# Retention scan, gated recurrence and quantised gated feed-forward over sequence tiles

A Trainium2 kernel in raw Bass, and a series of changes to it. Each change is traced through the code, then its result is given.

The sequence is cut into 32 tiles of 8 steps by 16 batch rows, and every engine runs the same software pipeline of phases from -3 to 34, with the middle phases in a `Fori` unrolled by four. In a middle phase several tiles are in flight: one is normalised and scanned, one is gated, one runs the eight recurrent steps, and older ones pass through the quantised feed-forward and are stored. The tensor engine builds the recurrent sums in `z_bank`, the scalar engine applies `Tanh`, and the vector and Pool engines form the split products `kept_hi` and `kept_lo`. The feed-forward weights are summed, scaled, rounded, clamped and cast in pieces during the first phases. All order between engines and DMA queues comes from explicit semaphores, with `after` turning a tile number into a count.

## The inputs

The reference program's inputs, by name, type and shape:

~~~text
x: float32 [16, 256, 256]
ctx_1024: float32 [16, 256, 256]
L0_xattn_Wi: float32 [256, 256]
L0_xattn_bi: float32 [256]
L0_xattn_Wg: float32 [256, 256]
L0_xattn_bg: float32 [256]
L0_xattn_A: float32 [256, 256]
L0_xattn_Bm: float32 [256, 256]
L0_xattn_Wo: float32 [256, 256]
L0_xattn_bo: float32 [256]
L0_xattn_decay: float32 [1, 16, 1]
L0_ffn_w_gate: float32 [1024, 256]
L0_ffn_w_up: float32 [1024, 256]
L0_ffn_w_down: float32 [256, 1024]
~~~

## The kernel

This version passes the check below.

~~~python
from contextlib import ExitStack
import concourse.bass as bass
from concourse import mybir
F32 = mybir.dt.float32
BF16 = mybir.dt.bfloat16
F16 = mybir.dt.float16
ALU = mybir.AluOpType
ACT = mybir.ActivationFunctionType
AX = mybir.AxisListType
P = 128
BATCH, SEQ, DIM, INNER = 16, 256, 256, 1024
STEPS = P // BATCH
TILES = SEQ // STEPS
KB = DIM // P
JB = INNER // P
HALF = INNER // 2
QUARTER = INNER // 4
LAST = STEPS - 1
LN_EPS = 1e-5
CLIP = 1e-5
QMAX = 127.0
KEPT_UNIT = 4096.0
A_PARTS = 3
SILU_PARTS = ((0,), (1,), (2, 3))
MAX_PARTS = ((0,), (1,), (2, 3))
MAGIC = 12582912.0
F16_MAGIC = 1536.0
F16_BITS = 0x6600
MAGIC_16 = MAGIC + F16_BITS
DOWN_BLOCKS = ((), (), (0,), (), (1, 2, 3, 4, 5, 6, 7))
KEPT_ON_VECTOR = 3
UNROLLED = 4
SUM_AT = ((-1, 4), (-1, 6), (0, 0), (0, 2), (0, 5), (0, 6))
TOTAL_AT = ((0, 0), (0, 3), (0, 7))
QUANTISE_AT = ((0, 2), (0, 3), (0, 6), (0, 7), (1, 1), (1, 3))
CAST_AT = ((0, 4), (0, 7), (1, 0), (1, 2), (1, 4), (1, 7))
FIRST_PHASE, FIRST_STEADY, FIRST_DRAINING, END_PHASE = -3, 5, TILES - 3, TILES + 3
def gated_recurrence_ffn(nc, x, ctx_t, wi, bi, wg, bg, a, bm, wo, bo, decay, w_gate, w_up, w_down, out):
    with ExitStack() as stack:
        def sb(name, shape, dt=F32):
            return stack.enter_context(nc.sbuf_tensor(name, shape, dt))
        def pair(name, shape, dt=F32):
            return [sb(f"{name}{n}", shape, dt) for n in range(2)]
        def bank(name, dt=F32):
            return stack.enter_context(nc.psum_tensor(name, [P, 2048 // (4 if dt == F32 else 2)], dt))
        def sem(name):
            return stack.enter_context(nc.semaphore(name))
        def sems(name, n):
            return [sem(f"{name}{k}") for k in range(n)]
        wi_sb, wg_sb, a_sb, bm_sb, wo_sb = (sb(n, [P, KB, DIM]) for n in ("wi_sb", "wg_sb", "a_sb", "bm_sb", "wo_sb"))
        bi_sb, bg_sb, decay_sb = (sb(n, [P, KB]) for n in ("bi_sb", "bg_sb", "decay_sb"))
        bo_sb = sb("bo_sb", [P, DIM])
        a_part = [sb(f"a_part{n}", [P, KB, DIM], BF16) for n in range(A_PARTS)]
        a_rest = [sb(f"a_rest{n}", [P, KB, DIM]) for n in range(A_PARTS)]
        w_f32 = [sb(f"w_f32_{m}", [P, 2 * INNER]) for m in range(3)]
        w_q = [sb(f"w_q_{m}", [P, 2 * INNER], BF16) for m in range(3)]
        wgate_q, wup_q = (w_q[m][:, :].rearrange("p (k n) -> p k n", k=KB) for m in range(2))
        wdown_q = w_q[2][:, :].rearrange("p (j n) -> p j n", j=JB)
        abs_junk = sb("abs_junk", [P, INNER])
        w_abs_sum = sb("w_abs_sum", [P, 2 * 3])
        w_total, w_mean, w_scale = (sb(n, [P, 3]) for n in ("w_total", "w_mean", "w_scale"))
        ident = sb("ident", [P, P])
        ident_f16 = sb("ident_f16", [P, P], F16)
        minus_half, eps = sb("minus_half", [P, 1]), sb("eps", [P, 1])
        ones = sb("ones", [P, DIM])
        decay_mask = sb("decay_mask", [P, KB, BATCH, STEPS + 1])
        x_in = pair("x_in", [P, DIM])
        ctx_in = pair("ctx_in", [P, KB, BATCH, STEPS])
        scan_in = sb("scan_in", [P, KB, BATCH, STEPS + 1])
        r_run = sb("r_run", [P, KB, BATCH, STEPS + 1])
        stats1, mv1, var1, rstd1 = sb("stats1", [P, 6]), sb("mv1", [P, 2]), sb("var1", [P, 1]), sb("rstd1", [P, 1])
        xn = sb("xn", [P, DIM])
        ret = sb("ret", [P, KB, STEPS, BATCH])
        inp = sb("inp", [P, KB, P])
        gate = sb("gate", [P, KB, STEPS, BATCH])
        scaled_gate = pair("scaled_gate", [P, KB, STEPS, BATCH])
        cand = sb("cand", [P, KB, P])
        kept = sb("kept", [P, KB, BATCH])
        kept_hi, kept_lo = sb("kept_hi", [P, KB, BATCH], F16), sb("kept_lo", [P, KB, BATCH], F16)
        state = pair("state", [P, KB, STEPS, BATCH])
        x_res = pair("x_res", [P, DIM])
        x2 = pair("x2", [P, DIM])
        stats_seen = sb("stats_seen", [P, 1])
        stats2, mv2, var2, rstd2 = sb("stats2", [P, 6]), sb("mv2", [P, 2]), sb("var2", [P, 1]), sb("rstd2", [P, 1])
        y = sb("y", [P, DIM])
        y_max, y_step, y_scale = sb("y_max", [P, 1]), sb("y_step", [P, 1]), sb("y_scale", [P, 1])
        y_round = sb("y_round", [P, DIM])
        yq_t = sb("yq_t", [P, KB, P], BF16)
        gu_step = pair("gu_step", [P, 2])
        sig = sb("sig", [P, INNER])
        h = sb("h", [P, INNER])
        h_max = sb("h_max", [P, len(MAX_PARTS)])
        h_top, h_clip, h_inv, h_scale = (sb(n, [P, 1]) for n in ("h_top", "h_clip", "h_inv", "h_scale"))
        d_step = pair("d_step", [P, 1])
        h_round = sb("h_round", [P, INNER])
        hq_t = sb("hq_t", [P, JB, P], BF16)
        x_out = pair("x_out", [P, DIM])
        z_bank = [bank(f"z_bank{n}") for n in range(2)]
        front, down_bank = bank("front"), bank("down_bank")
        g_bank, u_bank = [bank(f"g_bank{n}") for n in range(2)], [bank(f"u_bank{n}") for n in range(2)]
        z = [zb[:, 0:DIM].rearrange("p (k t b) -> p k t b", k=KB, b=BATCH) for zb in z_bank]
        xn_t = front[:, 0:DIM].rearrange("p (k t b) -> p k t b", k=KB, b=BATCH)
        inp_ps = front[:, DIM:2 * DIM].rearrange("p (k n) -> p k n", k=KB)
        gate_ps = front[:, 0:DIM].rearrange("p (k n) -> p k n", k=KB)
        h_t = front[:, :].bitcast(F16).rearrange("p (j n) -> p j n", j=JB)
        wo_ps = [zb[:, DIM:2 * DIM] for zb in z_bank]
        y_t = g_bank[0][:, :].bitcast(F16)[:, 0:DIM].rearrange("p (k n) -> p k n", k=KB)
        down_ps = down_bank[:, 0:DIM]
        def w_half(matrices, m, half):
            return matrices[m][:, half * INNER:(half + 1) * INNER]
        def low_half(rounded):
            return rounded[:, :].bitcast(F16).rearrange("p (n two) -> p n two", two=2)[:, :, 0]
        attn_w = sems("attn_w", 5)
        decay_loaded, small_w = sem("decay_loaded"), sem("small_w")
        ffn_w = sems("ffn_w", 3)
        x_loaded, ctx_loaded, res_loaded, stored = (sems(n, 2) for n in ("x_loaded", "ctx_loaded", "res_loaded", "stored"))
        pool_const, ident_zero, ident_done, mask_zero, mask_done, state_zero = (
            sem(n) for n in ("pool_const", "ident_zero", "ident_done", "mask_zero", "mask_done", "state_zero"))
        a_scaled, a_part_done, a_rest_done = sem("a_scaled"), sem("a_part_done"), sem("a_rest_done")
        w_summed, w_totalled, w_joined, w_meaned, w_scaled, w_rounded, w_clamped, w_ready = (
            sem(n) for n in ("w_summed", "w_totalled", "w_joined", "w_meaned", "w_scaled", "w_rounded", "w_clamped", "w_ready"))
        squared, carried, scanned = sem("squared"), sem("carried"), sem("scanned")
        stats1_done, mv1_done, var1_done, rstd1_done, xn_done = (
            sem(n) for n in ("stats1_done", "mv1_done", "var1_done", "rstd1_done", "xn_done"))
        xn_t_done, ret_done, wi_done, inp_done, wg_done, gate_done, scaled_gate_done, cand_done, bm_done, ac_done = (
            sem(n) for n in ("xn_t_done", "ret_done", "wi_done", "inp_done", "wg_done", "gate_done", "scaled_gate_done", "cand_done", "bm_done", "ac_done"))
        hi_done, kept_done, lo_done, z_done, state_done = (
            sems(n, STEPS) for n in ("hi_done", "kept_done", "lo_done", "z_done", "state_done"))
        bo_added, wo_done, x2_done, stats2_done, mv2_done, var2_done, rstd2_done = (
            sem(n) for n in ("bo_added", "wo_done", "x2_done", "stats2_done", "mv2_done", "var2_done", "rstd2_done"))
        y_done, y_max_done, y_step_done, y_scale_done, gu_step_done, y_round_done, y_t_done, yq_t_done = (
            sem(n) for n in ("y_done", "y_max_done", "y_step_done", "y_scale_done", "gu_step_done", "y_round_done",
                             "y_t_done", "yq_t_done"))
        g_done, u_done, sig_done = (sems(n, 2) for n in ("g_done", "u_done", "sig_done"))
        silu_done = sems("silu_done", len(SILU_PARTS))
        h_max_done = sems("h_max_done", len(MAX_PARTS))
        up_done = sems("up_done", 4)
        h_top_done, h_clip_done, h_inv_done, h_scale_done, d_step_done, h_round_done = (
            sem(n) for n in ("h_top_done", "h_clip_done", "h_inv_done", "h_scale_done", "d_step_done", "h_round_done"))
        h_t_done, hq_t_done, down_done, x2_copied, out_done = (
            sem(n) for n in ("h_t_done", "hq_t_done", "down_done", "x2_copied", "out_done"))
        def active(tile):
            base, off = tile
            return not isinstance(base, int) or 0 <= base + off < TILES
        def after(eng, semaphore, tile, back_by=0):
            base, off = tile
            count = base + (off + 1 - back_by)
            if isinstance(count, int):
                count = min(count, TILES)
            if not isinstance(count, int) or count > 0:
                eng.wait_ge(semaphore, count)
        def after_dma(eng, pair_of_sems, tile, back_by=0):
            base, off = tile
            off -= back_by
            count = base * 8 + ((off - off % 2) * 8 + 16)
            if not isinstance(count, int) or count > 0:
                eng.wait_ge(pair_of_sems[off % 2], count)
        def phases(eng, phase):
            for p in range(FIRST_PHASE, FIRST_STEADY):
                phase(0, p)
            with eng.Fori(FIRST_STEADY + 1, FIRST_DRAINING - UNROLLED + 2, UNROLLED) as i:
                for n in range(UNROLLED):
                    phase(i, n - 1)
            for p in range(FIRST_DRAINING, END_PHASE):
                phase(0, p)
        def state_before(eng, tile, s):
            b = tile[1] % 2
            if s == 0:
                after(eng, state_done[LAST], tile, 1)
                return state[1 - b][:, :, LAST, :]
            after(eng, state_done[s - 1], tile)
            return state[b][:, :, s - 1, :]
        def kept_parts(eng, ops, tile, s):
            ops.tensor_tensor(kept[:, :, :], state_before(eng, tile, s), scaled_gate[tile[1] % 2][:, :, s, :],
                              ALU.mult).then_inc(kept_done[s], 1)
            after(eng, kept_done[s], tile)
            after(eng, hi_done[s], tile)
            ops.tensor_tensor(kept_lo[:, :, :], kept[:, :, :], kept_hi[:, :, :], ALU.subtract).then_inc(lo_done[s], 1)
        block = stack.enter_context(nc.Block())
        @block.sync
        def _(sp):
            def load_front(tile):
                base, off = tile
                b = off % 2
                after(sp, xn_done, tile, 2)
                sp.dma_start(x_in[b][:, :], x[base + off, :, :]).then_inc(x_loaded[b], 16)
                after(sp, squared, tile, 2)
                sp.dma_start(ctx_in[b][:, :, :, :].rearrange("p k b t -> p (k b t)"),
                             ctx_t[base + off, :, :]).then_inc(ctx_loaded[b], 16)
            def phase(base, off):
                early, now, stored_tile = (base, off + 3), (base, off), (base, off - 3)
                if active(early):
                    load_front(early)
                if isinstance(base, int) and off == FIRST_PHASE:
                    sp.dma_start(decay_sb[:, :], decay).then_inc(decay_loaded, 16)
                if isinstance(base, int) and off == FIRST_PHASE + 2:
                    for m, src in enumerate((w_gate, w_up, w_down)):
                        sp.dma_start(w_f32[m][:, :], src).then_inc(ffn_w[m], 16)
                if isinstance(base, int) and off == FIRST_PHASE + 1:
                    sp.dma_start(bi_sb[:, :], bi).then_inc(small_w, 16)
                    sp.dma_start(bg_sb[:, :], bg).then_inc(small_w, 16)
                    sp.dma_start(bo_sb[:, :], bo.to_broadcast([P, DIM])).then_inc(small_w, 16)
                if active(now):
                    after(sp, x2_done, now, 2)
                    sp.dma_start(x_res[off % 2][:, :], x[base + off, :, :]).then_inc(res_loaded[off % 2], 16)
                if active(stored_tile):
                    after(sp, out_done, stored_tile)
                    sp.dma_start(out[base + (off - 3), :, :], x_out[(off - 3) % 2][:, :]).then_inc(
                        stored[(off - 3) % 2], 16)
            phases(sp, phase)
            for b in range(2):
                sp.wait_ge(stored[b], 16 * TILES // 2)
        @block.gpsimd
        def _(pool):
            nc.gpsimd.memset(minus_half[:, :], -0.5)
            nc.gpsimd.memset(eps[:, :], LN_EPS)
            nc.gpsimd.memset(ones[:, :], 1.0).then_inc(pool_const, 1)
            nc.gpsimd.memset(ident[:, :], 0.0).then_inc(ident_zero, 1)
            pool.wait_ge(ident_zero, 1)
            nc.gpsimd.affine_select(out=ident[:, :], in_=ident[:, :], compare_op=ALU.not_equal, fill=1.0, base=0,
                                    pattern=[[-1, P]], channel_multiplier=1).then_inc(ident_zero, 1)
            pool.wait_ge(ident_zero, 2)
            nc.gpsimd.tensor_copy(ident_f16[:, :], ident[:, :]).then_inc(ident_done, 1)
            pool.wait_ge(pool_const, 1)
            def reciprocal_root(rstd, var, mv, mv_ready, var_ready, rstd_ready, norm_read, tile):
                after(pool, mv_ready, tile)
                after(pool, norm_read, tile, 1)
                nc.gpsimd.tensor_tensor(var[:, :], mv[:, 1:2], eps[:, :], ALU.add).then_inc(var_ready, 1)
                after(pool, var_ready, tile)
                nc.gpsimd.tensor_tensor(rstd[:, :], var[:, :], minus_half[:, :], ALU.pow).then_inc(rstd_ready, 1)
            def phase(base, off):
                b = off % 2
                norm_tile, now, back_tile, h_tile = (base, off + 3), (base, off), (base, off - 1), (base, off - 2)
                for s in range(STEPS):
                    if s == KEPT_ON_VECTOR and active(back_tile):
                        reciprocal_root(rstd2, var2, mv2, mv2_done, var2_done, rstd2_done, y_done, back_tile)
                    if active(now) and s != KEPT_ON_VECTOR:
                        if s == 0:
                            after(pool, scaled_gate_done, now)
                        kept_parts(pool, nc.gpsimd, now, s)
                    if s == 4 and active(h_tile):
                        after(pool, x2_done, h_tile)
                        after_dma(pool, stored, h_tile, 2)
                        nc.gpsimd.tensor_tensor(x_out[b][:, :], x2[b][:, :], ones[:, :], ALU.mult).then_inc(x2_copied, 1)
                    if s == 6 and active(norm_tile):
                        reciprocal_root(rstd1, var1, mv1, mv1_done, var1_done, rstd1_done, xn_done, norm_tile)
                    if s == 7 and active(now):
                        after_dma(pool, res_loaded, now)
                        if isinstance(base, int) and off == 0:
                            pool.wait_ge(small_w, 48)
                        nc.gpsimd.tensor_tensor(x_res[b][:, :], x_res[b][:, :], bo_sb[:, :],
                                                ALU.add).then_inc(bo_added, 1)
            phases(pool, phase)
        @block.scalar
        def _(act):
            for n, (dst, src) in enumerate(((wi_sb, wi), (wg_sb, wg), (bm_sb, bm), (a_sb, a), (wo_sb, wo))):
                act.dma_start(dst[:, :, :].rearrange("p k n -> p (k n)"), src).then_inc(attn_w[n], 16)
            def sum_weights(piece):
                m, half = piece // 2, piece % 2
                act.wait_ge(ffn_w[m], 16)
                if piece:
                    act.wait_ge(w_summed, piece)
                nc.scalar.activation(abs_junk[:, :], w_half(w_f32, m, half), ACT.Abs,
                                     accum_out=w_abs_sum[:, piece:piece + 1]).then_inc(w_summed, 1)
            def cast_weights(piece):
                act.wait_ge(w_clamped, piece + 1)
                nc.scalar.activation(w_half(w_q, piece // 2, piece % 2), w_half(w_f32, piece // 2, piece % 2), ACT.Copy,
                                     bias=-MAGIC).then_inc(w_ready, 1)
            def sigmoid(tile, n, step):
                after(act, g_done[n], tile)
                after(act, gu_step_done, tile)
                after(act, silu_done[n + 1], tile, 1)
                nc.scalar.activation(sig[:, n * HALF:(n + 1) * HALF], g_bank[n][:, :], ACT.Sigmoid,
                                     scale=step[:, 0:1]).then_inc(sig_done[n], 1)
            def phase(base, off):
                b = off % 2
                norm_tile, front_tile, now = (base, off + 3), (base, off + 1), (base, off)
                back_tile, h_tile = (base, off - 1), (base, off - 2)
                static = isinstance(base, int)
                for s in range(STEPS):
                    if active(now):
                        if s == 0:
                            after(act, wo_done, now, 2)
                        after(act, z_done[s], now)
                        nc.scalar.activation(state[b][:, :, s, :], z[b][:, :, s, :],
                                             ACT.Tanh).then_inc(state_done[s], 1)
                    if static and (off, s) in SUM_AT:
                        sum_weights(SUM_AT.index((off, s)))
                    if static and (off, s) in CAST_AT:
                        cast_weights(CAST_AT.index((off, s)))
                    if s == 0 and active(h_tile):
                        sigmoid(h_tile, 1, gu_step[b])
                    if s == 1 and active(front_tile):
                        if isinstance(base, int) and off == -1:
                            act.wait_ge(small_w, 48)
                        after(act, wi_done, front_tile)
                        after(act, cand_done, front_tile, 1)
                        after(act, bm_done, front_tile, 1)
                        nc.scalar.activation(inp[:, 0, :], inp_ps[:, 0, :], ACT.Identity, bias=bi_sb[:, 0:1])
                        nc.scalar.activation(inp[:, 1, :], inp_ps[:, 1, :], ACT.Identity,
                                             bias=bi_sb[:, 1:2]).then_inc(inp_done, 1)
                    if s == 2 and active(norm_tile):
                        after_dma(act, ctx_loaded, norm_tile)
                        after(act, scanned, norm_tile, 1)
                        nc.scalar.activation(scan_in[:, :, :, 1:STEPS + 1], ctx_in[1 - b][:, :, :, :],
                                             ACT.Square).then_inc(squared, 1)
                    if s == 3 and active(front_tile):
                        after(act, wg_done, front_tile)
                        after(act, cand_done, front_tile, 1)
                        after(act, scaled_gate_done, front_tile, 1)
                        g = gate[:, :, :, :].rearrange("p k t b -> p k (t b)")
                        nc.scalar.activation(g[:, 0, :], gate_ps[:, 0, :], ACT.Sigmoid, bias=bg_sb[:, 0:1])
                        nc.scalar.activation(g[:, 1, :], gate_ps[:, 1, :], ACT.Sigmoid,
                                             bias=bg_sb[:, 1:2]).then_inc(gate_done, 1)
                    if s == 4 and active(h_tile):
                        after(act, h_scale_done, h_tile)
                        after(act, h_t_done, h_tile, 1)
                        nc.scalar.activation(h_round[:, :], h[:, :], ACT.Copy, bias=MAGIC_16,
                                             scale=h_scale[:, 0:1]).then_inc(h_round_done, 1)
                    if s == 5 and active(back_tile):
                        after(act, y_t_done, back_tile)
                        after(act, u_done[1], back_tile, 1)
                        nc.scalar.activation(yq_t[:, :, :], y_t, ACT.Copy, bias=-F16_MAGIC).then_inc(yq_t_done, 1)
                    if s == 5 and active(front_tile):
                        after(act, gate_done, front_tile)
                        after(act, kept_done[LAST], front_tile, 2)
                        nc.scalar.activation(scaled_gate[1 - b][:, :, :, :], gate[:, :, :, :], ACT.Copy,
                                             scale=KEPT_UNIT).then_inc(scaled_gate_done, 1)
                    if s == 6 and active(back_tile):
                        sigmoid(back_tile, 0, gu_step[1 - b])
                    if s == 7 and active(h_tile):
                        after(act, h_t_done, h_tile)
                        after(act, down_done, h_tile, 1)
                        nc.scalar.activation(hq_t[:, :, :], h_t, ACT.Copy, bias=-F16_MAGIC).then_inc(hq_t_done, 1)
            act.wait_ge(pool_const, 1)
            nc.scalar.activation(abs_junk[:, 0:1], ones[:, 0:1], ACT.Sigmoid)
            phases(act, phase)
        @block.vector
        def _(dve):
            def set_up():
                nc.vector.memset(decay_mask[:, :, :, :], 0.0).then_inc(mask_zero, 1)
                nc.vector.memset(state[1][:, :, LAST, :], 0.0).then_inc(state_zero, 1)
                nc.vector.memset(r_run[:, :, :, STEPS:STEPS + 1], 0.0).then_inc(state_zero, 1)
                dve.wait_ge(mask_zero, 1)
                dve.wait_ge(decay_loaded, 16)
                dve.wait_ge(pool_const, 1)
                for k in range(KB):
                    nc.vector.tensor_scalar(decay_mask[:, k, :, 1:STEPS + 1],
                                            ones[:, 0:P].rearrange("p (b t) -> p b t", b=BATCH),
                                            decay_sb[:, k:k + 1], None, ALU.mult).then_inc(mask_done, 1)
                dve.wait_ge(mask_done, KB)
                dve.wait_ge(state_zero, 2)
            def split_a():
                dve.wait_ge(attn_w[3], 16)
                nc.vector.tensor_scalar(a_rest[0][:, :, :], a_sb[:, :, :], 1.0 / KEPT_UNIT, None,
                                        ALU.mult).then_inc(a_scaled, 1)
                dve.wait_ge(a_scaled, 1)
                for n in range(A_PARTS):
                    if n:
                        dve.wait_ge(a_part_done, n)
                        nc.vector.tensor_tensor(a_rest[n][:, :, :], a_rest[n - 1][:, :, :], a_part[n - 1][:, :, :],
                                                ALU.subtract).then_inc(a_rest_done, 1)
                        dve.wait_ge(a_rest_done, n)
                    nc.vector.tensor_copy(a_part[n][:, :, :], a_rest[n][:, :, :]).then_inc(a_part_done, 1)
            def scale_weights(m):
                dve.wait_ge(w_totalled, m + 1)
                nc.vector.tensor_reduce(w_total[:, m:m + 1], down_bank[:, 2 * m:2 * m + 2], AX.X,
                                        ALU.add).then_inc(w_joined, 1)
                dve.wait_ge(w_joined, m + 1)
                nc.vector.tensor_scalar(w_mean[:, m:m + 1], w_total[:, m:m + 1], 1.0 / (DIM * INNER), CLIP, ALU.mult,
                                        ALU.max).then_inc(w_meaned, 1)
                dve.wait_ge(w_meaned, m + 1)
                nc.vector.reciprocal(w_scale[:, m:m + 1], w_mean[:, m:m + 1]).then_inc(w_scaled, 1)
                dve.wait_ge(w_scaled, m + 1)
            def quantise_weights(piece):
                m, w = piece // 2, w_half(w_f32, piece // 2, piece % 2)
                nc.vector.tensor_scalar(w, w, w_scale[:, m:m + 1], MAGIC, ALU.mult, ALU.add).then_inc(w_rounded, 1)
                dve.wait_ge(w_rounded, piece + 1)
                nc.vector.tensor_scalar(w, w, MAGIC - 1.0, MAGIC + 1.0, ALU.max, ALU.min).then_inc(w_clamped, 1)
            def recur(tile, s):
                if s == 0:
                    after(dve, scaled_gate_done, tile)
                nc.vector.tensor_tensor(kept_hi[:, :, :], state_before(dve, tile, s),
                                        scaled_gate[tile[1] % 2][:, :, s, :], ALU.mult).then_inc(hi_done[s], 1)
                if s == KEPT_ON_VECTOR:
                    kept_parts(dve, nc.vector, tile, s)
            def silu_part(tile, n, step):
                at, to = SILU_PARTS[n][0] * QUARTER, (SILU_PARTS[n][-1] + 1) * QUARTER
                half = at // HALF
                after(dve, sig_done[half], tile)
                if n == 0:
                    after(dve, h_round_done, tile, 1)
                nc.vector.scalar_tensor_tensor(h[:, at:to], g_bank[half][:, at - half * HALF:to - half * HALF],
                                               step[:, 0:1], sig[:, at:to], ALU.mult, ALU.mult).then_inc(silu_done[n], 1)
            def up_quarter(tile, q):
                n, at = q // 2, q % 2 * QUARTER
                after(dve, u_done[n], tile)
                after(dve, silu_done[min(q, len(SILU_PARTS) - 1)], tile)
                part = h[:, q * QUARTER:(q + 1) * QUARTER]
                nc.vector.tensor_tensor(part, part, u_bank[n][:, at:at + QUARTER], ALU.mult).then_inc(up_done[q], 1)
            def max_part(tile, n):
                for q in MAX_PARTS[n]:
                    after(dve, up_done[q], tile)
                after(dve, h_top_done, tile, 1)
                at, to = MAX_PARTS[n][0] * QUARTER, (MAX_PARTS[n][-1] + 1) * QUARTER
                nc.vector.tensor_reduce(h_max[:, n:n + 1], h[:, at:to], AX.X, ALU.max,
                                        apply_absolute_value=True).then_inc(h_max_done[n], 1)
            def phase(base, off):
                b = off % 2
                now, front_tile, next_tile, norm_tile = (base, off), (base, off + 1), (base, off + 2), (base, off + 3)
                back_tile, h_tile, last_tile = (base, off - 1), (base, off - 2), (base, off - 3)
                for s in range(STEPS):
                    if active(now):
                        recur(now, s)
                    if isinstance(base, int) and (off, s) in QUANTISE_AT:
                        piece = QUANTISE_AT.index((off, s))
                        if piece % 2 == 0:
                            scale_weights(piece // 2)
                        quantise_weights(piece)
                    if s == 0 and active(h_tile):
                        up_quarter(h_tile, 0)
                        silu_part(h_tile, 1, gu_step[b])
                        max_part(h_tile, 0)
                        up_quarter(h_tile, 1)
                    if s == 1 and active(h_tile):
                        max_part(h_tile, 1)
                        silu_part(h_tile, 2, gu_step[b])
                        up_quarter(h_tile, 2)
                    if s == 2:
                        if active(h_tile):
                            up_quarter(h_tile, 3)
                        if active(back_tile):
                            after(dve, wo_done, back_tile)
                            after(dve, bo_added, back_tile)
                            after(dve, x2_copied, back_tile, 2)
                            nc.vector.tensor_tensor(x2[1 - b][:, :], wo_ps[1 - b], x_res[1 - b][:, :],
                                                    ALU.add).then_inc(x2_done, 1)
                        if active(back_tile):
                            after(dve, x2_done, back_tile)
                            nc.vector.bn_stats(stats2[:, :], x2[1 - b][:, :]).then_inc(stats2_done, 1)
                        if active(back_tile):
                            after(dve, stats2_done, back_tile)
                            nc.vector.tensor_copy(stats_seen[:, :], stats2[:, 0:1])
                            nc.vector.bn_aggr(mv2[:, :], stats2[:, :]).then_inc(mv2_done, 1)
                    if s == 3:
                        if active(h_tile):
                            max_part(h_tile, 2)
                        if active(back_tile):
                            after(dve, rstd2_done, back_tile)
                            nc.vector.tensor_scalar(y[:, :], x2[1 - b][:, :], mv2[:, 0:1], rstd2[:, :], ALU.subtract,
                                                    ALU.mult).then_inc(y_done, 1)
                    if s == 4:
                        if active(h_tile):
                            for n in range(len(MAX_PARTS)):
                                after(dve, h_max_done[n], h_tile)
                            nc.vector.tensor_reduce(h_top[:, :], h_max[:, :], AX.X, ALU.max).then_inc(h_top_done, 1)
                        if active(back_tile):
                            after(dve, y_done, back_tile)
                            nc.vector.tensor_reduce(y_max[:, :], y[:, :], AX.X, ALU.max,
                                                    apply_absolute_value=True).then_inc(y_max_done, 1)
                        if active(h_tile):
                            after(dve, h_top_done, h_tile)
                            nc.vector.tensor_scalar(h_clip[:, :], h_top[:, :], gu_step[b][:, 1:2], CLIP, ALU.mult, ALU.max).then_inc(h_clip_done, 1)
                        if active(back_tile):
                            after(dve, y_max_done, back_tile)
                            nc.vector.tensor_scalar(y_step[:, :], y_max[:, :], CLIP, 1.0 / QMAX, ALU.max,
                                                    ALU.mult).then_inc(y_step_done, 1)
                        if active(h_tile):
                            after(dve, h_clip_done, h_tile)
                            nc.vector.reciprocal(h_inv[:, :], h_clip[:, :]).then_inc(h_inv_done, 1)
                        if active(back_tile):
                            after(dve, y_step_done, back_tile)
                            nc.vector.reciprocal(y_scale[:, :], y_step[:, :]).then_inc(y_scale_done, 1)
                        if active(h_tile):
                            after(dve, h_inv_done, h_tile)
                            after(dve, h_round_done, h_tile, 1)
                            nc.vector.tensor_scalar(h_scale[:, :], h_inv[:, :], QMAX, gu_step[b][:, 1:2], ALU.mult,
                                                    ALU.mult).then_inc(h_scale_done, 1)
                        if active(back_tile):
                            after(dve, y_scale_done, back_tile)
                            after(dve, y_t_done, back_tile, 1)
                            nc.vector.tensor_scalar(y_round[:, :], y[:, :], y_scale[:, :], MAGIC_16, ALU.mult,
                                                    ALU.add).then_inc(y_round_done, 1)
                    if s == 5 and active(front_tile):
                        after(dve, gate_done, front_tile)
                        after(dve, inp_done, front_tile)
                        after(dve, ac_done, front_tile, 1)
                        nc.vector.scalar_tensor_tensor(
                            cand[:, :, :].rearrange("p k n -> p (k n)"),
                            gate[:, :, :, :].rearrange("p k t b -> p (k t b)"), 1.0,
                            inp[:, :, :].rearrange("p k n -> p (k n)"), ALU.subtract, ALU.mult,
                            reverse0=True).then_inc(cand_done, 1)
                    if s == 5 and active(norm_tile):
                        after_dma(dve, x_loaded, norm_tile)
                        nc.vector.bn_stats(stats1[:, :], x_in[1 - b][:, :]).then_inc(stats1_done, 1)
                    if s == 5 and active(back_tile):
                        nc.vector.tensor_scalar(gu_step[1 - b][:, :], w_mean[:, 0:2], y_step[:, :], None,
                                                ALU.mult).then_inc(gu_step_done, 1)
                    if s == 5 and active(h_tile):
                        nc.vector.tensor_scalar(d_step[b][:, :], h_clip[:, :], 1.0 / QMAX, w_mean[:, 2:3], ALU.mult,
                                                ALU.mult).then_inc(d_step_done, 1)
                    if s == 5 and active(norm_tile):
                        after(dve, scanned, norm_tile, 1)
                        after(dve, xn_done, norm_tile, 1)
                        after(dve, stats1_done, norm_tile)
                        nc.vector.tensor_copy(scan_in[:, :, :, 0:1], r_run[:, :, :, STEPS:STEPS + 1]).then_inc(carried, 1)
                        nc.vector.bn_aggr(mv1[:, :], stats1[:, :]).then_inc(mv1_done, 1)
                    if s == 5 and active(next_tile):
                        after(dve, xn_t_done, next_tile)
                        after(dve, scanned, next_tile)
                        after(dve, wi_done, next_tile, 1)
                        nc.vector.tensor_tensor(ret[:, :, :, :], xn_t,
                                                r_run[:, :, :, 1:STEPS + 1].rearrange("p k b t -> p k t b"),
                                                ALU.mult).then_inc(ret_done, 1)
                    if s == 6 and active(last_tile):
                        after(dve, down_done, last_tile)
                        after(dve, d_step_done, last_tile)
                        after(dve, x2_copied, last_tile)
                        nc.vector.scalar_tensor_tensor(x_out[1 - b][:, :], down_ps, d_step[1 - b][:, :],
                                                       x_out[1 - b][:, :], ALU.mult, ALU.add).then_inc(out_done, 1)
                    if s == 6 and active(norm_tile):
                        after(dve, squared, norm_tile)
                        after(dve, carried, norm_tile)
                        after(dve, ret_done, norm_tile, 1)
                        nc.vector.tensor_tensor_scan(
                            r_run[:, :, :, :].rearrange("p k b t -> p (k b t)"),
                            decay_mask[:, :, :, :].rearrange("p k b t -> p (k b t)"),
                            scan_in[:, :, :, :].rearrange("p k b t -> p (k b t)"), 0.0, ALU.mult,
                            ALU.add).then_inc(scanned, 1)
                    if s == 7 and active(norm_tile):
                        after(dve, rstd1_done, norm_tile)
                        after(dve, xn_t_done, norm_tile, 1)
                        nc.vector.tensor_scalar(xn[:, :], x_in[1 - b][:, :], mv1[:, 0:1], rstd1[:, :], ALU.subtract,
                                                ALU.mult).then_inc(xn_done, 1)
                    if s == 7 and active(back_tile):
                        silu_part(back_tile, 0, gu_step[1 - b])
                if isinstance(base, int) and off == -2:
                    split_a()
            set_up()
            phases(dve, phase)
        @block.tensor
        def _(pe):
            def product(out_ps, weights, moving, done):
                for n in range(KB):
                    for k in range(KB):
                        last = nc.tensor.matmul(out_ps[:, n, :], weights[:, k, n * P:(n + 1) * P], moving[:, k, :],
                                                start=(k == 0), stop=(k == KB - 1))
                last.then_inc(done, 1)
            def into_z(b, n, weights, moving, start=False):
                for k in range(KB):
                    last = nc.tensor.matmul(z_bank[b][:, n * P:(n + 1) * P], weights[:, k, n * P:(n + 1) * P],
                                            moving[:, k, :], start=(start and k == 0), stop=True, skip_group_check=True)
                return last
            def step_products(tile, s, kept_part, parts):
                for part in range(parts):
                    for n in range(KB):
                        for k in range(KB):
                            last = nc.tensor.matmul(z[tile[1] % 2][:, n, s, :], a_part[part][:, k, n * P:(n + 1) * P],
                                                    kept_part[:, k, :], start=False, stop=True, skip_group_check=True)
                return last
            def inner_block(weights, ps, n, k):
                return nc.tensor.matmul(ps[:, :], yq_t[:, k, :], weights[:, k, n * HALF:(n + 1) * HALF],
                                        start=(k == 0), stop=(k == KB - 1))
            def inner_product(tile, weights, ps, n, done):
                for k in range(KB):
                    last = inner_block(weights, ps, n, k)
                last.then_inc(done, 1)
            def down_part(tile, blocks):
                for j in blocks:
                    if j == 0:
                        after(pe, hq_t_done, tile)
                        after(pe, out_done, tile, 1)
                    last = nc.tensor.matmul(down_ps, hq_t[:, j, :], wdown_q[:, j, :], start=(j == 0),
                                            stop=(j == JB - 1))
                    if j == JB - 1:
                        last.then_inc(down_done, 1)
            def phase(base, off):
                b = off % 2
                static = isinstance(base, int)
                now, front_tile, next_tile = (base, off), (base, off + 1), (base, off + 2)
                back_tile, h_tile, last_tile = (base, off - 1), (base, off - 2), (base, off - 3)
                for s in range(STEPS):
                    if active(now):
                        if static and off == 0 and s == 0:
                            pe.wait_ge(a_part_done, A_PARTS)
                        after(pe, hi_done[s], now)
                        step_products(now, s, kept_hi, A_PARTS)
                        after(pe, lo_done[s], now)
                        step_products(now, s, kept_lo, A_PARTS - 1).then_inc(z_done[s], 1)
                    if s == 0 and active(front_tile):
                        if static and off == -1:
                            pe.wait_ge(attn_w[0], 16)
                        after(pe, ret_done, front_tile)
                        after(pe, hq_t_done, last_tile)
                        product(inp_ps, wi_sb, ret[:, :, :, :].rearrange("p k t b -> p k (t b)"), wi_done)
                    if static and (off, s) in TOTAL_AT:
                        m = TOTAL_AT.index((off, s))
                        pe.wait_ge(w_summed, 2 * m + 2)
                        if m:
                            pe.wait_ge(w_joined, m)
                        nc.tensor.matmul(down_bank[:, 2 * m:2 * m + 2], ones[:, 0:P], w_abs_sum[:, 2 * m:2 * m + 2],
                                         start=True, stop=True).then_inc(w_totalled, 1)
                    if s == 0 and active(h_tile):
                        after(pe, up_done[3], h_tile, 1)
                        inner_block(wup_q, u_bank[1], 1, 0)
                    if s == 1 and active(h_tile):
                        inner_block(wup_q, u_bank[1], 1, 1).then_inc(u_done[1], 1)
                    if s == 1 and active(back_tile):
                        if static and off == 1:
                            pe.wait_ge(attn_w[4], 16)
                        after(pe, state_done[LAST], back_tile)
                        st = state[1 - b][:, :, :, :].rearrange("p k t b -> p k (t b)")
                        for k in range(KB):
                            last = nc.tensor.matmul(wo_ps[1 - b], st[:, k, :], wo_sb[:, k, :], start=(k == 0),
                                                    stop=(k == KB - 1))
                        last.then_inc(wo_done, 1)
                    if s == 2 and active(front_tile):
                        if static and off == -1:
                            pe.wait_ge(attn_w[1], 16)
                        after(pe, inp_done, front_tile)
                        product(gate_ps, wg_sb, inp, wg_done)
                    if s == 3 and active(front_tile):
                        if static and off == -1:
                            pe.wait_ge(attn_w[2], 16)
                        after(pe, x2_done, back_tile)
                        for n in range(KB):
                            last = into_z(1 - b, n, bm_sb, inp, start=(n == 0))
                        last.then_inc(bm_done, 1)
                    if s < len(DOWN_BLOCKS) and active(last_tile):
                        if static and off == 3 and s == 0:
                            pe.wait_ge(w_ready, 6)
                        down_part(last_tile, DOWN_BLOCKS[s])
                    if s == 4 and active(next_tile):
                        after(pe, xn_done, next_tile)
                        after(pe, gate_done, front_tile)
                        for k in range(KB):
                            last = nc.tensor.transpose(front[:, k * P:(k + 1) * P], xn[:, k * P:(k + 1) * P],
                                                       ident[:, :])
                        last.then_inc(xn_t_done, 1)
                    if s == 5 and active(back_tile):
                        after(pe, y_round_done, back_tile)
                        after(pe, silu_done[1], back_tile, 1)
                        for k in range(KB):
                            last = nc.tensor.transpose(y_t[:, k, :], low_half(y_round)[:, k * P:(k + 1) * P],
                                                       ident_f16[:, :])
                        last.then_inc(y_t_done, 1)
                    if s == 5 and active(front_tile):
                        if static and off == -1:
                            pe.wait_ge(attn_w[3], 16)
                        after(pe, cand_done, front_tile)
                        into_z(1 - b, 0, a_sb, cand)
                        into_z(1 - b, 1, a_sb, cand).then_inc(ac_done, 1)
                    if s == 6 and active(back_tile):
                        if static and off == 1:
                            pe.wait_ge(w_ready, 4)
                        after(pe, yq_t_done, back_tile)
                        inner_product(back_tile, wgate_q, g_bank[0], 0, g_done[0])
                    if s == 6 and active(h_tile):
                        after(pe, h_round_done, h_tile)
                        after(pe, ret_done, next_tile)
                        after(pe, gate_done, front_tile)
                        for j in range(JB):
                            last = nc.tensor.transpose(h_t[:, j, :], low_half(h_round)[:, j * P:(j + 1) * P],
                                                       ident_f16[:, :])
                        last.then_inc(h_t_done, 1)
                    if s == 7 and active(back_tile):
                        after(pe, up_done[1], back_tile, 1)
                        inner_product(back_tile, wup_q, u_bank[0], 0, u_done[0])
                        after(pe, silu_done[2], back_tile, 1)
                        inner_product(back_tile, wgate_q, g_bank[1], 1, g_done[1])
            pe.wait_ge(ident_done, 1)
            phases(pe, phase)
_INS = ["x", "ctx_t", "wi", "bi", "wg", "bg", "a", "bm", "wo", "bo", "decay", "w_gate", "w_up", "w_down"]
def kernel(x, ctx_1024, L0_xattn_Wi, L0_xattn_bi, L0_xattn_Wg, L0_xattn_bg, L0_xattn_A, L0_xattn_Bm, L0_xattn_Wo,
           L0_xattn_bo, L0_xattn_decay, L0_ffn_w_gate, L0_ffn_w_up, L0_ffn_w_down):
    import numpy as np
    import concourse.bacc as bacc
    from concourse import mybir as _mybir
    from concourse.bass_utils import run_bass_kernel_spmd
    def by_feature(v):
        return np.ascontiguousarray(np.asarray(v).reshape(KB, P).T)
    def transposed(w):
        w = np.asarray(w)
        return np.ascontiguousarray(w.T.reshape(-1, P, w.shape[0]).transpose(1, 0, 2).reshape(P, -1))
    x, ctx = np.asarray(x), np.asarray(ctx_1024)
    heads = np.asarray(L0_xattn_decay).reshape(-1)
    arrays = {
        "x": x.reshape(BATCH, TILES, STEPS, DIM).transpose(1, 2, 0, 3).reshape(TILES, P, DIM),
        "ctx_t": ctx.reshape(BATCH, TILES, STEPS, KB, P).transpose(1, 4, 3, 0, 2).reshape(TILES, P, DIM),
        "wi": transposed(L0_xattn_Wi), "bi": by_feature(L0_xattn_bi),
        "wg": transposed(L0_xattn_Wg), "bg": by_feature(L0_xattn_bg),
        "a": transposed(L0_xattn_A), "bm": transposed(L0_xattn_Bm),
        "wo": transposed(L0_xattn_Wo), "bo": np.asarray(L0_xattn_bo).reshape(1, DIM),
        "decay": by_feature(np.repeat(heads, DIM // heads.size)),
        "w_gate": transposed(L0_ffn_w_gate), "w_up": transposed(L0_ffn_w_up), "w_down": transposed(L0_ffn_w_down),
    }
    arrays = {name: np.ascontiguousarray(v) for name, v in arrays.items()}
    nc = bacc.Bacc("TRN2", target_bir_lowering=False, num_devices=1)
    args = [nc.dram_tensor(n, arrays[n].shape, _mybir.dt.from_np(arrays[n].dtype), kind="ExternalInput").ap()
            for n in _INS]
    args.append(nc.dram_tensor("out", (TILES, P, DIM), _mybir.dt.float32, kind="ExternalOutput").ap())
    gated_recurrence_ffn(nc, *args)
    got = run_bass_kernel_spmd(nc, [arrays], core_ids=[0]).results[0]["out"]
    return got.reshape(TILES, STEPS, BATCH, DIM).transpose(2, 0, 1, 3).reshape(BATCH, SEQ, DIM)
~~~

## The check

Each version is built for the chip and then run in the instruction-level simulator with its race detector on. The run must end, and the outputs must be finite and agree with the reference within bounds. A version can fail by a data race (a PSUM bank conflict among them), a semaphore race, a deadlock, NaN or inf, wrong values, a read of memory that it has not written, or a refusal by the build. The simulator fills memory that was never written with NaN and refuses most reads of bytes that still belong to an earlier tile.

## Change 1, to the kernel above

~~~diff
--- before.py
+++ after.py
@@ -32,8 +32,13 @@
 UNROLLED = 4
 SUM_AT = ((-1, 4), (-1, 6), (0, 0), (0, 2), (0, 5), (0, 6))
 TOTAL_AT = ((0, 0), (0, 3), (0, 7))
-QUANTISE_AT = ((0, 2), (0, 3), (0, 6), (0, 7), (1, 1), (1, 3))
-CAST_AT = ((0, 4), (0, 7), (1, 0), (1, 2), (1, 4), (1, 7))
+CAST_AT = ((0, 4), (0, 7), (1, 0), (1, 2), (1, 4), (2, 2))
+WEIGHTS_AT = {
+    (0, 1): (("mean", 0),), (0, 2): (("inverse", 0), ("round", 0)), (0, 3): (("clamp", 0), ("round", 1)),
+    (0, 4): (("clamp", 1), ("mean", 1)), (0, 5): (("inverse", 1),), (0, 6): (("round", 2), ("clamp", 2)),
+    (0, 7): (("round", 3),), (1, 0): (("clamp", 3), ("mean", 2)), (1, 1): (("inverse", 2), ("round", 4)),
+    (1, 3): (("clamp", 4),), (1, 6): (("round", 5),), (1, 7): (("clamp", 5),),
+}
 FIRST_PHASE, FIRST_STEADY, FIRST_DRAINING, END_PHASE = -3, 5, TILES - 3, TILES + 3
 def gated_recurrence_ffn(nc, x, ctx_t, wi, bi, wg, bg, a, bm, wo, bo, decay, w_gate, w_up, w_down, out):
     with ExitStack() as stack:
@@ -362,21 +367,24 @@
                                                 ALU.subtract).then_inc(a_rest_done, 1)
                         dve.wait_ge(a_rest_done, n)
                     nc.vector.tensor_copy(a_part[n][:, :, :], a_rest[n][:, :, :]).then_inc(a_part_done, 1)
-            def scale_weights(m):
-                dve.wait_ge(w_totalled, m + 1)
-                nc.vector.tensor_reduce(w_total[:, m:m + 1], down_bank[:, 2 * m:2 * m + 2], AX.X,
-                                        ALU.add).then_inc(w_joined, 1)
-                dve.wait_ge(w_joined, m + 1)
-                nc.vector.tensor_scalar(w_mean[:, m:m + 1], w_total[:, m:m + 1], 1.0 / (DIM * INNER), CLIP, ALU.mult,
-                                        ALU.max).then_inc(w_meaned, 1)
-                dve.wait_ge(w_meaned, m + 1)
-                nc.vector.reciprocal(w_scale[:, m:m + 1], w_mean[:, m:m + 1]).then_inc(w_scaled, 1)
-                dve.wait_ge(w_scaled, m + 1)
-            def quantise_weights(piece):
-                m, w = piece // 2, w_half(w_f32, piece // 2, piece % 2)
-                nc.vector.tensor_scalar(w, w, w_scale[:, m:m + 1], MAGIC, ALU.mult, ALU.add).then_inc(w_rounded, 1)
-                dve.wait_ge(w_rounded, piece + 1)
-                nc.vector.tensor_scalar(w, w, MAGIC - 1.0, MAGIC + 1.0, ALU.max, ALU.min).then_inc(w_clamped, 1)
+            def prepare_weights(what, n):
+                m, w = n // 2, w_half(w_f32, n // 2, n % 2) if what in ("round", "clamp") else None
+                if what == "mean":
+                    dve.wait_ge(w_totalled, n + 1)
+                    nc.vector.tensor_reduce(w_total[:, n:n + 1], down_bank[:, 2 * n:2 * n + 2], AX.X,
+                                            ALU.add).then_inc(w_joined, 1)
+                    dve.wait_ge(w_joined, n + 1)
+                    nc.vector.tensor_scalar(w_mean[:, n:n + 1], w_total[:, n:n + 1], 1.0 / (DIM * INNER), CLIP, ALU.mult,
+                                            ALU.max).then_inc(w_meaned, 1)
+                if what == "inverse":
+                    dve.wait_ge(w_meaned, n + 1)
+                    nc.vector.reciprocal(w_scale[:, n:n + 1], w_mean[:, n:n + 1]).then_inc(w_scaled, 1)
+                if what == "round":
+                    dve.wait_ge(w_scaled, m + 1)
+                    nc.vector.tensor_scalar(w, w, w_scale[:, m:m + 1], MAGIC, ALU.mult, ALU.add).then_inc(w_rounded, 1)
+                if what == "clamp":
+                    dve.wait_ge(w_rounded, n + 1)
+                    nc.vector.tensor_scalar(w, w, MAGIC - 1.0, MAGIC + 1.0, ALU.max, ALU.min).then_inc(w_clamped, 1)
             def recur(tile, s):
                 if s == 0:
                     after(dve, scaled_gate_done, tile)
@@ -412,11 +420,9 @@
                 for s in range(STEPS):
                     if active(now):
                         recur(now, s)
-                    if isinstance(base, int) and (off, s) in QUANTISE_AT:
-                        piece = QUANTISE_AT.index((off, s))
-                        if piece % 2 == 0:
-                            scale_weights(piece // 2)
-                        quantise_weights(piece)
+                    if isinstance(base, int):
+                        for what, n in WEIGHTS_AT.get((off, s), ()):
+                            prepare_weights(what, n)
                     if s == 0 and active(h_tile):
                         up_quarter(h_tile, 0)
                         silu_part(h_tile, 1, gu_step[b])
~~~

This change splits `scale_weights` and `quantise_weights` into mean, inverse, round and clamp pieces of `prepare_weights`, placed by `WEIGHTS_AT`, and moves the last cast to (2, 2). Two things are to be checked: whether every piece and cast follows its producer through `w_totalled`, `w_meaned`, `w_scaled`, `w_rounded` and `w_clamped` without a circular wait, and whether `w_mean` is complete before `gu_step` and `d_step` read it.

The three `TOTAL_AT` matmuls stand at (0, 0), (0, 3) and (0, 7); the means wait for `w_totalled` 1, 2 and 3 at (0, 1), (0, 4) and (1, 0). The later two matmuls need `w_joined` 1 and 2, raised by the means at (0, 1) and (0, 4). The inverses at (0, 2), (0, 5) and (1, 1) wait for `w_meaned` n + 1. Rounds run in index order behind `w_scaled` m + 1, and clamp n waits for `w_rounded` n + 1. Clamps stand at (0, 3), (0, 4), (0, 6), (1, 0), (1, 3), (1, 7); casts at (0, 4), (0, 7), (1, 0), (1, 2), (1, 4), (2, 2). PE asks for `w_ready` 4 at (1, 6) and 6 at (3, 0). Each wait names an earlier step or an earlier DVE instruction, so no circle forms.

`gu_step` first reads `w_mean[:, 0:2]` at (1, 5); the inverse at (0, 5) already held DVE for `w_meaned` 2. `d_step` first reads `w_mean[:, 2:3]` at (2, 5); the inverse at (1, 1) held DVE for 3. Both reads find finished columns.

Verdict: it passes the check.

Result: the version passed the check.

## Change 2, to the kernel above

~~~diff
--- before.py
+++ after.py
@@ -193,6 +193,7 @@
                     load_front(early)
                 if isinstance(base, int) and off == FIRST_PHASE:
                     sp.dma_start(decay_sb[:, :], decay).then_inc(decay_loaded, 16)
+                    sp.dma_start(wi_sb[:, :, :].rearrange("p k n -> p (k n)"), wi).then_inc(attn_w[0], 16)
                 if isinstance(base, int) and off == FIRST_PHASE + 2:
                     for m, src in enumerate((w_gate, w_up, w_down)):
                         sp.dma_start(w_f32[m][:, :], src).then_inc(ffn_w[m], 16)
~~~

This change adds, in the sync engine's first phase, a DMA of `wi` into `wi_sb` that increments `attn_w[0]`, while the scalar engine's loading loop stays as printed. Two things are to be checked: whether `pe.wait_ge(attn_w[0], 16)` guarantees that all writes to `wi_sb` have landed before `product` reads it, and whether all DMA writes to `wi_sb` are ordered among themselves.

The scalar engine's loop still starts with `(wi_sb, wi)` and raises `attn_w[0]` by 16; the new sync-engine DMA raises it by another 16, so 32 arrive and PE waits for 16. The Trainium skill's page "DMA: Bandwidth & Descriptors" says a DMA's 16 is the sum of increments from engines that finish separately, and that two DMAs in flight on one semaphore can fill each other's count. The same eight engines of each transfer can reach 16 with half the partitions unfilled, so this wait does not cover `wi_sb`.

Both DMAs write all of `wi_sb`. The scalar engine issues its copy with no wait ahead of it. In phase -3 the sync engine computes `after(sp, xn_done, tile, 2)` for tile 0 as count -1, which emits nothing, and `squared` likewise, so its copy also waits for nothing. They sit on two queues with no semaphore between them: an unordered write over a write. It is met first, since PE reaches `product` only in phase -1. Both copies carry the same bytes, so their order does not change what finally stands in `wi_sb`; the shared count is what can let PE read too early.

Verdict: it fails with a data race.

Result: the version failed with a data race.

~~~text
RaceCondition: Single-core race (core 0)
WRITE(wi_sb) without proper synchronization with prior op WRITE(wi_sb) that updates attn_w0 to 16, but this WRITE only waited on attn_w0 >= 0. Both are SDMA packets (numbered per (queue, engine) ring, over the whole run, in the order their producers registered them): prior is packets on HWDGE queue of Activation (qActDynamicHW) engines 0,1,2,3,4,5,6,7,8,9,10,11,12,13,14,15 (#0 on engine 0); current is packets on HWDGE queue of SP (qSPDynamicHW) engines 0,1,2,3,4,5,6,7,8,9,10,11,12,13,14,15 (#3 on engine 0): different DMA queues, and nothing but a waited semaphore orders packets across queues.  [cut]
[cut]
~~~

## Change 3, on top of change 1

~~~diff
--- before.py
+++ after.py
@@ -27,7 +27,7 @@
 F16_MAGIC = 1536.0
 F16_BITS = 0x6600
 MAGIC_16 = MAGIC + F16_BITS
-DOWN_BLOCKS = ((), (), (0,), (), (1, 2, 3, 4, 5, 6, 7))
+DOWN_BLOCKS = ((), (), (0,1), (2,), (3, 4, 5, 6, 7))
 KEPT_ON_VECTOR = 3
 UNROLLED = 4
 SUM_AT = ((-1, 4), (-1, 6), (0, 0), (0, 2), (0, 5), (0, 6))
@@ -337,8 +337,6 @@
                         after(act, h_t_done, h_tile)
                         after(act, down_done, h_tile, 1)
                         nc.scalar.activation(hq_t[:, :, :], h_t, ACT.Copy, bias=-F16_MAGIC).then_inc(hq_t_done, 1)
-            act.wait_ge(pool_const, 1)
-            nc.scalar.activation(abs_junk[:, 0:1], ones[:, 0:1], ACT.Sigmoid)
             phases(act, phase)
         @block.vector
         def _(dve):
@@ -431,16 +429,17 @@
                     if s == 1 and active(h_tile):
                         max_part(h_tile, 1)
                         silu_part(h_tile, 2, gu_step[b])
-                        up_quarter(h_tile, 2)
                     if s == 2:
                         if active(h_tile):
-                            up_quarter(h_tile, 3)
+                            up_quarter(h_tile, 2)
                         if active(back_tile):
                             after(dve, wo_done, back_tile)
                             after(dve, bo_added, back_tile)
                             after(dve, x2_copied, back_tile, 2)
                             nc.vector.tensor_tensor(x2[1 - b][:, :], wo_ps[1 - b], x_res[1 - b][:, :],
                                                     ALU.add).then_inc(x2_done, 1)
+                        if active(h_tile):
+                            up_quarter(h_tile, 3)
                         if active(back_tile):
                             after(dve, x2_done, back_tile)
                             nc.vector.bn_stats(stats2[:, :], x2[1 - b][:, :]).then_inc(stats2_done, 1)
@@ -499,13 +498,9 @@
                     if s == 5 and active(norm_tile):
                         after_dma(dve, x_loaded, norm_tile)
                         nc.vector.bn_stats(stats1[:, :], x_in[1 - b][:, :]).then_inc(stats1_done, 1)
-                    if s == 5 and active(back_tile):
-                        nc.vector.tensor_scalar(gu_step[1 - b][:, :], w_mean[:, 0:2], y_step[:, :], None,
-                                                ALU.mult).then_inc(gu_step_done, 1)
-                    if s == 5 and active(h_tile):
-                        nc.vector.tensor_scalar(d_step[b][:, :], h_clip[:, :], 1.0 / QMAX, w_mean[:, 2:3], ALU.mult,
-                                                ALU.mult).then_inc(d_step_done, 1)
                     if s == 5 and active(norm_tile):
+                        if isinstance(base, int) and off == FIRST_PHASE:
+                            set_up()
                         after(dve, scanned, norm_tile, 1)
                         after(dve, xn_done, norm_tile, 1)
                         after(dve, stats1_done, norm_tile)
@@ -518,12 +513,12 @@
                         nc.vector.tensor_tensor(ret[:, :, :, :], xn_t,
                                                 r_run[:, :, :, 1:STEPS + 1].rearrange("p k b t -> p k t b"),
                                                 ALU.mult).then_inc(ret_done, 1)
-                    if s == 6 and active(last_tile):
-                        after(dve, down_done, last_tile)
-                        after(dve, d_step_done, last_tile)
-                        after(dve, x2_copied, last_tile)
-                        nc.vector.scalar_tensor_tensor(x_out[1 - b][:, :], down_ps, d_step[1 - b][:, :],
-                                                       x_out[1 - b][:, :], ALU.mult, ALU.add).then_inc(out_done, 1)
+                    if s == 6 and active(back_tile):
+                        nc.vector.tensor_scalar(gu_step[1 - b][:, :], w_mean[:, 0:2], y_step[:, :], None,
+                                                ALU.mult).then_inc(gu_step_done, 1)
+                    if s == 6 and active(h_tile):
+                        nc.vector.tensor_scalar(d_step[b][:, :], h_clip[:, :], 1.0 / QMAX, w_mean[:, 2:3], ALU.mult,
+                                                ALU.mult).then_inc(d_step_done, 1)
                     if s == 6 and active(norm_tile):
                         after(dve, squared, norm_tile)
                         after(dve, carried, norm_tile)
@@ -533,6 +528,12 @@
                             decay_mask[:, :, :, :].rearrange("p k b t -> p (k b t)"),
                             scan_in[:, :, :, :].rearrange("p k b t -> p (k b t)"), 0.0, ALU.mult,
                             ALU.add).then_inc(scanned, 1)
+                    if s == 6 and active(last_tile):
+                        after(dve, down_done, last_tile)
+                        after(dve, d_step_done, last_tile)
+                        after(dve, x2_copied, last_tile)
+                        nc.vector.scalar_tensor_tensor(x_out[1 - b][:, :], down_ps, d_step[1 - b][:, :],
+                                                       x_out[1 - b][:, :], ALU.mult, ALU.add).then_inc(out_done, 1)
                     if s == 7 and active(norm_tile):
                         after(dve, rstd1_done, norm_tile)
                         after(dve, xn_t_done, norm_tile, 1)
@@ -542,7 +543,6 @@
                         silu_part(back_tile, 0, gu_step[1 - b])
                 if isinstance(base, int) and off == -2:
                     split_a()
-            set_up()
             phases(dve, phase)
         @block.tensor
         def _(pe):
~~~

This change redistributes `DOWN_BLOCKS`, drops the scalar warm-up, moves `set_up` into the first phase, and reorders vector work on `up_quarter`, `gu_step`, `d_step` and `x_out`. Two things are to be checked: whether `set_up` finishes before any engine reads `r_run`, `decay_mask` or `state[1]`, and whether the moved `gu_step`, `d_step` and `x_out` instructions keep their producers and consumers ordered without a circular wait.

In phase -3 only `norm_tile` is active, so DVE issues one `bn_stats` on `x_in` and then `set_up()`. It needs `decay_loaded` and `pool_const`, both raised by code that waits for nothing from DVE, and ends with `dve.wait_ge(mask_done, KB)` and `dve.wait_ge(state_zero, 2)`. The `r_run` copy, the scan over `decay_mask` and `ret` follow on DVE. Pool reads `state[1]` in phase 0 behind `scaled_gate_done`, which descends from `gate_done`, `wg_done`, `inp_done`, `wi_done` and DVE's later `ret_done`. All these reads follow the set-up.

At step 6 `gu_step` reads `y_step` and `d_step` reads `h_clip`; DVE waited for `y_step_done` and `h_clip_done` at step 4. The scalar `sigmoid` waits for `gu_step_done`, and between `recur(now, 6)` and `gu_step` DVE waits for no other engine. `silu_part` at step 7 then takes `sig_done[0]`. `x_out` needs `down_done`, from blocks 0 to 7 issued once each in steps 2 to 4, plus `d_step_done` and `x2_copied` from the preceding phase. PE's `after(pe, out_done, tile, 1)` asks only for the preceding tile, so no circle closes. Quarters 2 and 3 at step 2 wait for `silu_done[2]` from DVE's step 1 and `u_done[1]` from PE's step 1; the `x2` sum that now precedes quarter 3 waits for `wo_done` from PE's step 1 and for Pool counts of the preceding phase, and `max_part(h_tile, 2)` still follows both quarters at step 3. The dropped warm-up was the scalar engine's one reader of `ones`, and PE's read of `ones` still follows `hi_done[0]`, which DVE raises after `set_up()`.

Verdict: it passes the check.

Result: the version passed the check.

## Change 4, on top of change 3

~~~diff
--- before.py
+++ after.py
@@ -27,7 +27,7 @@
 F16_MAGIC = 1536.0
 F16_BITS = 0x6600
 MAGIC_16 = MAGIC + F16_BITS
-DOWN_BLOCKS = ((), (), (0,1), (2,), (3, 4, 5, 6, 7))
+DOWN_BLOCKS = ((), (), (0,), (), (1, 2, 3, 4, 5, 6, 7))
 KEPT_ON_VECTOR = 3
 UNROLLED = 4
 SUM_AT = ((-1, 4), (-1, 6), (0, 0), (0, 2), (0, 5), (0, 6))
@@ -198,6 +198,7 @@
                     load_front(early)
                 if isinstance(base, int) and off == FIRST_PHASE:
                     sp.dma_start(decay_sb[:, :], decay).then_inc(decay_loaded, 16)
+                    sp.dma_start(wi_sb[:, :, :].rearrange("p k n -> p (k n)"), wi).then_inc(attn_w[0], 16)
                 if isinstance(base, int) and off == FIRST_PHASE + 2:
                     for m, src in enumerate((w_gate, w_up, w_down)):
                         sp.dma_start(w_f32[m][:, :], src).then_inc(ffn_w[m], 16)
@@ -258,7 +259,9 @@
             phases(pool, phase)
         @block.scalar
         def _(act):
-            for n, (dst, src) in enumerate(((wi_sb, wi), (wg_sb, wg), (bm_sb, bm), (a_sb, a), (wo_sb, wo))):
+            act.wait_ge(pool_const, 1)
+            nc.scalar.activation(abs_junk[:, 0:1], ones[:, 0:1], ACT.Sigmoid)
+            for n, (dst, src) in enumerate(((wg_sb, wg), (bm_sb, bm), (a_sb, a), (wo_sb, wo)), start=1):
                 act.dma_start(dst[:, :, :].rearrange("p k n -> p (k n)"), src).then_inc(attn_w[n], 16)
             def sum_weights(piece):
                 m, half = piece // 2, piece % 2
@@ -429,17 +432,16 @@
                     if s == 1 and active(h_tile):
                         max_part(h_tile, 1)
                         silu_part(h_tile, 2, gu_step[b])
+                        up_quarter(h_tile, 2)
                     if s == 2:
                         if active(h_tile):
-                            up_quarter(h_tile, 2)
+                            up_quarter(h_tile, 3)
                         if active(back_tile):
                             after(dve, wo_done, back_tile)
                             after(dve, bo_added, back_tile)
                             after(dve, x2_copied, back_tile, 2)
                             nc.vector.tensor_tensor(x2[1 - b][:, :], wo_ps[1 - b], x_res[1 - b][:, :],
                                                     ALU.add).then_inc(x2_done, 1)
-                        if active(h_tile):
-                            up_quarter(h_tile, 3)
                         if active(back_tile):
                             after(dve, x2_done, back_tile)
                             nc.vector.bn_stats(stats2[:, :], x2[1 - b][:, :]).then_inc(stats2_done, 1)
~~~

This change restores the earlier `DOWN_BLOCKS` and `up_quarter` placement, moves the `wi` load to the sync engine, and puts a `Sigmoid` warm-up before the scalar engine's remaining loads. Two things are to be checked: whether each `attn_w` semaphore still counts exactly the one load its waiter expects, and whether the `up_quarter` calls in their restored places still follow `u_done` and `silu_done` without a circular wait.

The sync engine's DMA of `wi` is the one writer of `wi_sb` and raises `attn_w[0]` by 16; nothing holds it, because the phase -3 counts for tile 0 in `load_front` are negative. The scalar tuple has four entries with `start=1`: `wg`, `bm`, `a`, `wo` raise `attn_w[1]` to `attn_w[4]`, 16 each. PE waits on indices 0 to 4 before `wi_sb`, `wg_sb`, `bm_sb`, `a_sb` and `wo_sb`, and `split_a` waits on 3. The scalar loads now follow `act.wait_ge(pool_const, 1)`, raised by a Pool memset that waits for nothing. Each count belongs to one load.

At step 1 `up_quarter(h_tile, 2)` follows `silu_part(h_tile, 2, gu_step[b])` and waits for `silu_done[2]` and `u_done[1]`. PE raises `u_done[1]` at its step 1, after the products that need `hi_done[1]`, which `recur` issues at the head of DVE's step 1. Block 0 of that product waited for `up_done[3]` of the preceding tile, finished a phase earlier. Quarter 3 at step 2 uses the same two semaphores. `max_part(h_tile, 2)` at step 3 waits for `up_done[2]` and `up_done[3]`, so neither quarter waits on its own consumer.

Verdict: it passes the check.

Result: the version passed the check.

## Change 5, on top of change 1

~~~diff
--- before.py
+++ after.py
@@ -198,6 +198,7 @@
                     load_front(early)
                 if isinstance(base, int) and off == FIRST_PHASE:
                     sp.dma_start(decay_sb[:, :], decay).then_inc(decay_loaded, 16)
+                    sp.dma_start(wi_sb[:, :, :].rearrange("p k n -> p (k n)"), wi).then_inc(attn_w[0], 16)
                 if isinstance(base, int) and off == FIRST_PHASE + 2:
                     for m, src in enumerate((w_gate, w_up, w_down)):
                         sp.dma_start(w_f32[m][:, :], src).then_inc(ffn_w[m], 16)
@@ -258,7 +259,9 @@
             phases(pool, phase)
         @block.scalar
         def _(act):
-            for n, (dst, src) in enumerate(((wi_sb, wi), (wg_sb, wg), (bm_sb, bm), (a_sb, a), (wo_sb, wo))):
+            act.wait_ge(pool_const, 1)
+            nc.scalar.activation(abs_junk[:, 0:1], ones[:, 0:1], ACT.Sigmoid)
+            for n, (dst, src) in enumerate(((wg_sb, wg), (bm_sb, bm), (a_sb, a), (wo_sb, wo)), start=1):
                 act.dma_start(dst[:, :, :].rearrange("p k n -> p (k n)"), src).then_inc(attn_w[n], 16)
             def sum_weights(piece):
                 m, half = piece // 2, piece % 2
@@ -337,8 +340,6 @@
                         after(act, h_t_done, h_tile)
                         after(act, down_done, h_tile, 1)
                         nc.scalar.activation(hq_t[:, :, :], h_t, ACT.Copy, bias=-F16_MAGIC).then_inc(hq_t_done, 1)
-            act.wait_ge(pool_const, 1)
-            nc.scalar.activation(abs_junk[:, 0:1], ones[:, 0:1], ACT.Sigmoid)
             phases(act, phase)
         @block.vector
         def _(dve):
@@ -506,6 +507,8 @@
                         nc.vector.tensor_scalar(d_step[b][:, :], h_clip[:, :], 1.0 / QMAX, w_mean[:, 2:3], ALU.mult,
                                                 ALU.mult).then_inc(d_step_done, 1)
                     if s == 5 and active(norm_tile):
+                        if isinstance(base, int) and off == FIRST_PHASE:
+                            set_up()
                         after(dve, scanned, norm_tile, 1)
                         after(dve, xn_done, norm_tile, 1)
                         after(dve, stats1_done, norm_tile)
@@ -542,7 +545,6 @@
                         silu_part(back_tile, 0, gu_step[1 - b])
                 if isinstance(base, int) and off == -2:
                     split_a()
-            set_up()
             phases(dve, phase)
         @block.tensor
         def _(pe):
~~~

This change moves the `wi` load to the sync engine, puts the scalar warm-up before the remaining loads, and calls `set_up` inside the vector engine's first phase. Two things are to be checked: whether `set_up` completes before the first reads of `r_run`, `decay_mask` and `state[1]` on every engine, and whether each `attn_w` semaphore is raised by exactly the load its waiter needs.

`set_up()` runs when `off == FIRST_PHASE` at step 5, after a lone `bn_stats`, and finishes with waits for `mask_done` 2 and `state_zero` 2. After it DVE issues the `tensor_copy` from `r_run` and, at step 6, the scan that reads `decay_mask`; both buffers are read only on DVE. The zeroed `state[1]` slice is read in phase 0 by `recur` on DVE and by `kept_parts` on Pool. Pool first waits for `scaled_gate_done` 1. That value needs the gate product, which needs `inp_done`, `wi_done` and the `ret_done` that DVE raises in phase -2. Every first read comes after the set-up. Its inputs `pool_const` and `decay_loaded` need nothing from DVE.

`attn_w[0]` gets 16 from the sync engine's single `wi` load. `start=1` over `wg`, `bm`, `a`, `wo` gives `attn_w[1]` through `attn_w[4]` 16 each. PE's five waits for 16 precede `wi_sb`, `wg_sb`, `bm_sb`, `a_sb` and `wo_sb` in that index order, and `split_a` uses index 3 for `a_sb`. The scalar engine's `pool_const` wait holds its four loads until Pool's memset of `ones`, which waits for nothing, so all five counts arrive.

Verdict: it passes the check.

Result: the version passed the check.
